# A change to a kernel

A Trainium2 kernel in raw Bass. Each change is traced through the code before it is run; then its result is given, and at the end why.

## The inputs

The reference program's inputs, by name, type and shape:

~~~text
x: float32 [6250, 128]
src: int32 [106250]
dst: int32 [106250]
edge_attr_128: float32 [106250, 128]
L0_gnn_phm_rule: float32 [4, 4, 4]
L0_gnn_W: float32 [4, 32, 32]
L0_gnn_bias: float32 [128]
L0_gnn_beta: float32 []
L1_gnn_W: float32 [128, 128]
L1_gnn_a: float32 [64]
~~~

## The kernel

This version passes the check below. Parts that the changes do not touch are left out, as marked.

~~~python
import concourse.bass as bass
from concourse import mybir
from contextlib import ExitStack
F32 = mybir.dt.float32
BF16 = mybir.dt.bfloat16
I32 = mybir.dt.int32
ALU = mybir.AluOpType
ACT = mybir.ActivationFunctionType
P = 128
def sweep(eng, count, unroll, stages, reach=2):
    def static_step(s):
        for lag, stage in stages:
            if 0 <= s - lag < count:
                stage(s - lag, (s - lag) % unroll, (s - lag) // unroll)
    turns = (count - 1) // unroll
    first = -(-(max(lag for lag, _ in stages) + reach) // unroll)
    for s in range(first * unroll):
        static_step(s)
    with eng.Fori(first, turns) as i:
        for u in range(unroll):
            for lag, stage in stages:
                stage(i * unroll + (u - lag), (u - lag) % unroll, i if u >= lag else i - 1)
    for s in range(turns * unroll, count + max(lag for lag, _ in stages)):
        static_step(s)
def apart(eng):
    eng.nop(nofuse=True)
def later(item, n):
    return not isinstance(item, int) or item >= n
def gnn_kernel(nc, x_in, src_in, dst_in, ea_in, rule_in, w0_in, bias_in, beta_in, w1_in, a_in, out):
    N, D = x_in.shape
    E = src_in.shape[0]
    PH = rule_in.shape[0]
    DB = D // PH
    HD = a_in.shape[0] // 2
    H = D // HD
    GB = 4
    GE = GB * P
    RING = 8
    NG = -(-E // (GE * RING)) * RING
    NB = NG * GB
    CT = -(-NB // P)
    FULL = E // P
    NT = -(-N // P)
    LAST = N - (NT - 1) * P
    NBAT = -(-NT // GB)
    assert NT % GB == 1 and (NT // GB) % 2 == 0 and NG % RING == 0
    TW = D + 2 * H
    BIG = 2.0 ** 126
    NOWHERE = -100000
    EPS = 1e-5
# ... lines 51 to 56 stand in the diff
        def sb(name, shape, dt=F32):
            return ctx.enter_context(nc.sbuf_tensor(name, shape, dt))
        def sem(name):
            return ctx.enter_context(nc.semaphore(name))
        def sems(name, n):
            return [sem(f"{name}{i}") for i in range(n)]
        h_dram = nc.dram_tensor("h_dram", [N, D], F32, kind="Internal").ap()
        wx_dram = nc.dram_tensor("wx_dram", [N + WIN, TW], F32, kind="Internal").ap()
        flag_dram = nc.dram_tensor("flag_dram", [NB * P + P], BF16, kind="Internal").ap()
        blk_dram = nc.dram_tensor("blk_dram", [2, CT * P], I32, kind="Internal").ap()
        ident = sb("ident", [P, P])
        iota_i = sb("iota_i", [P, P], I32)
        iota_f = sb("iota_f", [P, P])
# ... lines 70 to 75 stand in the diff
        beta = sb("beta", [P, 1])
        bias_row = sb("bias_row", [1, D])
# ... lines 78 to 82 left out
        w1_aug = sb("w1_aug", [P, TW])
# ... lines 84 to 89 left out
        packed = sb("packed", [1, CT * P // GB], I32)
        part = sb("part", [1, CT * P // GB], I32)
# ... lines 92 to 115 stand in the diff
        flags = sb("flags", [P, 2, HALF * GE + 1], BF16)
        window = sb("window", [P, RING, GB, H])
        score = sb("score", [P, 2, GE])
        run_max = sb("run_max", [P, 2, GE])
        seg_max = sb("seg_max", [P, 2, GE])
        diff = sb("diff", [P, 2, GE])
        drop = sb("drop", [P, RING])
        scale = sb("scale", [P, RING])
# ... lines 124 to 127 left out
        onehotT = sb("onehotT", [P, 2, GE])
# ... lines 129 to 142 stand in the diff
        base_found = sem("base_found")
        key_rows = sem("key_rows")
        src_rows = sem("src_rows")
        table_T = sem("table_T")
        table_out = sem("table_out")
# ... lines 148 to 152 left out
        a_made = sem("a_made")
# ... lines 154 to 176 stand in the diff
        fin_out = sem("fin_out")
        out_stored = sems("out_stored", 2)
        def layer_sems(k):
            return dict(
                listed=sems(f"listed{k}_", 2),
                flagged=sems(f"flagged{k}_", 2),
                loaded=sems(f"loaded{k}_", RING),
# ... lines 184 to 199 left out
                merged=sem(f"merged{k}"),
                factored=sem(f"factored{k}"),
# ... lines 202 to 214 stand in the diff
        def offsets(eng, g):
            word = eng.value_load(packed[0:1, bass.ds(g, 1)], min_val=0, max_val=(WIN - P) * (1 + OFF + OFF * OFF))
# ... lines 217 to 219 left out
        @block.sync
# ... lines 221 to 233 stand in the diff
            for flat, tile in ((dst_in, dst_i), (src_in, src_i)):
# ... lines 235 to 239 left out
            sp.dma_start(prev_i[0:1, 0, 1:P], dst_in[0:P - 1].rearrange("(a e) -> a e", a=1)).then_inc(edges_in, 16)
            sp.dma_start(prev_i[1:P, 0, :], rows(dst_in, P - 1, P - 1)).then_inc(edges_in, 16)
            sp.dma_start(prev_i[:, 1:ct, :], dst_in[P * P - 1:ct * P * P - 1].rearrange("(t c e) -> c t e", c=P, e=P)
                         ).then_inc(edges_in, 16)
# ... lines 244 to 249 stand in the diff
            for i in range(PH):
# ... lines 251 to 255 left out
            for h in range(H):
                with nc.allow_non_contiguous_dma(reason="a vector of 32 numbers onto partitions"):
# ... lines 258 to 264 stand in the diff
                    sp.dma_start(h_dram[bass.ds(b * GE, GE), :].rearrange("(t p) d -> p t d", p=P),
                                 hn[:, u, :, :]).then_inc(h_stored[u], 16)
            sweep(sp, NBAT, 2, [(0, store_h)])
            sp.wait_ge(const_ready, 1)
# ... lines 269 to 314 left out
            sp.wait_ge(table_out, 2 * CT)
# ... lines 316 to 319 left out
            sweep_edges(sp, [(0, load0), (1, flags0)])
# ... lines 321 to 333 stand in the diff
                    load_lists(g, s, use, L1)
                if later(g, RING):
# ... lines 336 to 338 left out
                for b in range(GB):
                    sp.dma_start(window[:, s, b, :], wx_dram[bass.ds(first + offset[b], P), D + H:TW]).then_inc(L1["windowed"][s], 16)
# ... lines 341 to 360 left out
        def _(pool):
            pool.memset(dst_i[:, CT - 1, :], NOWHERE).then_inc(pads_in, 1)
            pool.memset(prev_i[:, :, :], NOWHERE).then_inc(pads_in, 1)
            pool.memset(src_i[:, CT - 1, :], 0).then_inc(pads_in, 1)
            pool.memset(ident[:, :], 0.0).then_inc(self_pool, 1)
# ... lines 366 to 413 stand in the diff
                base = sum(loads0(q) for q in range(s, min(g, NG) if isinstance(g, int) else 0, RING))
                want = 16 * (base + loads0(g)) if isinstance(g, int) else 16 * (use + 1)
# ... lines 416 to 418 left out
                for b in range(GB):
                    pool.indirect_dma_start(msg[:, s, b, 0:D], None, h_dram,
# ... lines 421 to 429 stand in the diff
                    pool.wait_ge(L1["multiplied"], g - (RING - 1))
                apart(pool)
                for b in range(GB):
                    pool.indirect_dma_start(msg[:, s, b, :], None, wx_dram,
# ... lines 434 to 466 stand in the diff
                if isinstance(g, int) and g == 0:
                    if read_out is not None:
                        act.wait_ge(read_out, 2 * NBAT)
                    act.activation(acc[:, :, 0:WIN], sums[:, par, :, :], ACT.Copy).then_inc(k["merged"], 1)
# ... lines 471 to 475 left out
                act.activation(carried[:, :], acc[:, :, bass.ds(node, 1)].rearrange("p k a -> p (k a)"), ACT.Copy,
                               scale=scale[:, s:s + 1]).then_inc(k["acts"], 1)
                act.wait_ge(k["acts"], g)
                apart(act)
                act.activation(acc[:, 0, bass.ds(node, 1)], sums[:, par, 0, 0:1], ACT.Identity,
                               bias=carried[:, 0:1])
                act.activation(acc[:, 1, bass.ds(node, 1)], sums[:, par, 1, 0:1], ACT.Identity,
                               bias=carried[:, 1:2])
                act.activation(acc[:, :, bass.ds(node + 1, WIN - 1)], sums[:, par, :, 1:WIN], ACT.Copy
# ... lines 485 to 491 stand in the diff
                    act.wait_ge(L0["shifted"], g - 1)
                act.activation(score[:, s % 2, :], bank[s % 2][:, :], ACT.Copy, scale=beta[:, 0:1]
                               ).then_inc(L0["scored"], 1)
            def weigh0(g, s, use):
# ... lines 496 to 501 left out
                act.activation(scale[:, s:s + 1], drop[:, s:s + 1], ACT.Exp).then_inc(L0["factored"], 1)
            def merge0(g, s, use):
                merge(g, s, use, L0, None)
# ... lines 505 to 535 stand in the diff
                    act.wait_ge(L1["summed"], g - (WGT - 1))
                act.activation(wgt[:, s % WGT, :, :].rearrange("p b (h d) -> p (b h) d", h=H),
                               logit_d[:, s % 2, :].rearrange("p (k a) -> p k a", a=1).to_broadcast([P, GB * H, HD]),
                               ACT.Exp).then_inc(L1["weighed"], 1)
                act.activation(scale[:, s:s + 1], bank[3][:, 64 + s:65 + s], ACT.Exp).then_inc(L1["factored"], 1)
            def spread1(g, s, use):
# ... lines 542 to 544 left out
                act.activation(onehotT[:, s % 2, :], bank[0][:, :], ACT.Copy).then_inc(L1["spread"], 1)
            def merge1(g, s, use):
# ... lines 547 to 588 stand in the diff
            dve.wait_ge(base_found, 1)
            link(dve.tensor_tensor(start_f[:, :, 0], dst_f[:, :, 0], bank[0][:, 0:CT], ALU.subtract))
# ... lines 591 to 595 left out
            link(dve.tensor_tensor(start_f[:, :, :], dst_i[:, :, :], prev_i[:, :, :], ALU.not_equal))
# ... lines 597 to 611 stand in the diff
            link(dve.tensor_tensor(packed[:, :], packed[:, :], off_b[:, :, 2], ALU.bitwise_or))
            link(dve.tensor_scalar(part[:, :], packed[:, :], 9, None, ALU.logical_shift_left))
# ... lines 614 to 622 left out
            for j in range(2):
                ins = dve.tensor_scalar(a_heads[:, j * H:(j + 1) * H], head_mask[:, :], a_col[:, j:j + 1], None, ALU.mult)
# ... lines 625 to 676 left out
            def one_hot0(g, s, use):
# ... lines 678 to 696 stand in the diff
                rows = LAST if last else P
                dve.wait_ge(mid_out, b + 1)
# ... lines 699 to 709 stand in the diff
                dve.wait_ge(L1["gathered"][s], 64 * (use + 1))
# ... lines 711 to 713 left out
                dve.tensor_tensor(logit_v[:, :].rearrange("p (b h) -> p b h", h=H),
                                  bank[2][:, 0:GB * H].rearrange("p (b h) -> p b h", h=H),
                                  msg[:, s, :, D:D + H], ALU.add).then_inc(L1["logits"], 1)
# ... lines 717 to 722 left out
            def shift1(g, s, use):
                dve.wait_ge(L1["unturned"], g + 1)
                if later(g, 2):
                    dve.wait_ge(L1["weighed"], g - 1)
                dve.tensor_tensor(logit_d[:, s % 2, :], logit[:, s % WGT, :], bank[3][:, 0:GB * H], ALU.subtract
                                  ).then_inc(L1["shifted"], 1)
# ... lines 729 to 746 stand in the diff
                if later(b, 2):
# ... lines 748 to 754 stand in the diff
            pe.wait_ge(setup_dve, 1)
            pe.matmul(bank[0][:, 0:CT], group_pick[:, :], dst_f[:, :, 0], start=True, stop=True).then_inc(base_found, 1)
            pe.wait_ge(src_rows, 1)
            pe.wait_ge(key_rows, 1)
            for t in range(CT):
                if t:
                    pe.wait_ge(table_out, 2 * t - 1)
# ... lines 762 to 805 left out
            def layer_out(b, u, use):
                last = isinstance(b, int) and b == NBAT - 1
# ... lines 808 to 810 left out
                elif b == 0:
                    pe.wait_ge(L0["merged"], NG)
                for t in range(1 if last else GB):
                    rows = LAST if last else P
                    where = sums[0:rows, u, 0, t * D:(t + 1) * D]
                    pe.matmul(where, aggT[:, u, t * P:t * P + rows], phm[:, :, :].rearrange("p j b -> p (j b)"),
                              start=True, stop=False, skip_group_check=True)
# ... lines 818 to 844 stand in the diff
                    pe.wait_ge(L1["spread"], g)
                for b in range(GB):
                    ins = pe.transpose(bank[0][:, b * P:(b + 1) * P], onehot[:, s, b, :], ident[:, :])
                ins.then_inc(L1["onehotsT"], 1)
            def targets1(g, s, use):
# ... lines 850 to 853 left out
                for b in range(GB):
                    ins = pe.matmul(bank[2][:, b * H:(b + 1) * H], onehotT[:, s % 2, b * P:(b + 1) * P], window[:, s, b, :],
# ... lines 856 to 864 left out
            def unturn1(g, s, use):
# ... lines 866 to 871 left out
                for b in range(GB):
                    ins = pe.transpose(bank[3][:, b * H:(b + 1) * H], seg_max[0:H, s % 2, b * P:(b + 1) * P], ident[0:H, 0:H])
                ins.then_inc(L1["unturned"], 1)
            def sums1(g, s, use):
                segment_sums(g, s, use, L1, None)
# ... lines 877 to 888 stand in the diff
# ... lines 889 to 906 left out
~~~

## The check

Each version is built for the chip and then run in the instruction-level simulator with its race detector on. The run must end, and the outputs must be finite and agree with the reference within bounds. A version can fail by a data race, a semaphore race, a deadlock, NaN or inf, wrong values, a read of memory that it has not written, or a refusal by the build. The simulator fills memory that was never written with NaN and refuses most reads of bytes that still belong to an earlier tile. The race detector takes semaphore waits and drains, with what follows from them, as order. Queue order serves between TensorE's matmuls and transposes, except in the row-tile case below; on another engine it does not order a compute instruction's write after an earlier compute instruction's read, whatever the distance. It also counts as data races, when nothing orders them, two engines on one PSUM bank and 32-partition quadrant, reads included; two matmuls from different row tiles of one tiling mode into one bank and quadrant; and two Pool instructions in which different Q7 cores both read or both write the same 16 partitions, the cores being counted from each operand's start partition. A wait on an engine's compute instruction covers its earlier compute instructions. Most reads of SBUF or PSUM bytes last written under another tensor's name are refused, padding included.

## Change 1, to the kernel above

~~~diff
--- before.py
+++ after.py
@@ -51,6 +51,7 @@
     WIN = GE
     HALF = RING // 2
     OFF = 512
+    WXB = 4
     WGT = 4
     ctx = ExitStack()
     with ctx:
@@ -70,6 +71,7 @@
         group_pick = sb("group_pick", [P, P])
         head_mask = sb("head_mask", [P, H])
         head_spread = sb("head_spread", [H, D])
+        head_pick = sb("head_pick", [P, H])
         ones_row = sb("ones_row", [1, P])
         junk = sb("junk", [1, 1])
         zero_row = sb("zero_row", [1, WIN], BF16)
@@ -92,24 +94,23 @@
         meta = sb("meta", [P, CT * P // GB, 2 * GB], I32)
         nodes = sb("nodes", [P, NT, D])
         hn = sb("hn", [P, 2, GB, D])
+        hn_row = hn[:, :, :, :].rearrange("p u t d -> p u (t d)")
         hT = sb("hT", [P, 2, GE])
-        stats = sb("stats", [P, 2, GB, 6])
-        mv = sb("mv", [P, 2, GB, 2])
-        rstd = sb("rstd", [P, 2, GB])
-        shift = sb("shift", [P, 2, GB])
-        log_var = sb("log_var", [P, 2, GB])
-        eps = sb("eps", [P, 1])
+        stats = sb("stats", [P, NT, 6])
+        mean_2 = sb("mean_2", [P, NT])
+        spread_v = sb("spread_v", [P, NT])
+        newton = sb("newton", [P, NT])
+        norm = sb("norm", [P, 2, NT])
+        norm_b = sb("norm_b", [P, 2, 2, GB])
         inv = sb("inv", [P, GE])
+        inv_head = sb("inv_head", [P, GB * H])
         aggT = sb("aggT", [P, 2, GE])
-        wx = sb("wx", [P, 2, GB, TW])
         pos = sb("pos", [P, 2, GE])
         elu_e = sb("elu_e", [P, 2, GE])
         fin = sb("fin", [P, 2, GE])
         def over(buffer):
             flat = buffer[:, :, :] if len(buffer.shape) == 3 else buffer[:, :, :, :].rearrange("p a b c -> p a (b c)")
             return flat.rearrange("p a b -> p (a b)")[:, 0:CT * P].rearrange("p (t e) -> p t e", e=P)
-        dst_i, prev_i, src_i = (over(b).bitcast(I32) for b in (pos, elu_e, fin))
-        dst_f, src_f, start_f = (over(b) for b in (aggT, hT, wx))
         acc = sb("acc", [P, 2, N + WIN])
         msg = sb("msg", [P, RING, GB, TW])
         meta_g = sb("meta_g", [P, RING, 2 * GB], I32)
@@ -129,14 +130,17 @@
         logit_v = sb("logit_v", [P, GB * H])
         logit = sb("logit", [P, WGT, GB * H])
         logit_d = sb("logit_d", [P, 2, GB * H])
+        dst_i, prev_i, src_i = (over(b).bitcast(I32) for b in (pos, elu_e, fin))
+        dst_f, src_f, start_f = (over(b) for b in (aggT, hT, seg_max))
         sums = ctx.enter_context(nc.psum_tensor("sums", [P, 2, 2, WIN], F32))
         bank = [ctx.enter_context(nc.psum_tensor(f"bank{i}", [P, GE], F32)) for i in range(4)]
+        LDX = 5
         const_ready = sem("const_ready")
         self_pool = sem("self_pool")
         pads_in = sem("pads_in")
         edges_in = sem("edges_in")
         weights_in = sem("weights_in")
-        x_loaded = sem("x_loaded")
+        x_loaded = sems("x_loaded", LDX)
         node_pad = sem("node_pad")
         setup_dve = sem("setup_dve")
         picks_asked = sem("picks_asked")
@@ -154,23 +158,28 @@
         aug_psum = sem("aug_psum")
         aug_ready = sem("aug_ready")
         phm_ready = sem("phm_ready")
-        ln0_stats = sem("ln0_stats")
-        ln0_h = sem("ln0_h")
+        measured = sem("measured")
+        normed = sem("normed")
+        ln0_numbers = sem("ln0_numbers")
+        ln0_h = sems("ln0_h", 2)
+        ln0_part = sem("ln0_part")
         ln0_sum = sem("ln0_sum")
         h_stored = sems("h_stored", 2)
-        self_ln = sem("self_ln")
         mid_agg = sem("mid_agg")
         mid_out = sem("mid_out")
-        mid_stats = sem("mid_stats")
+        mid_numbers = sem("mid_numbers")
         mid_h = sem("mid_h")
         mid_hT_psum = sem("mid_hT_psum")
         mid_hT = sem("mid_hT")
         mid_wx_psum = sem("mid_wx_psum")
         mid_wx = sem("mid_wx")
-        wx_stored = sems("wx_stored", 2)
+        wx_stored = sems("wx_stored", WXB)
         pads_stored = sem("pads_stored")
-        fin_agg = sem("fin_agg")
+        fin_num = sem("fin_num")
+        fin_den = sem("fin_den")
         fin_psum = sem("fin_psum")
+        fin_inv = sem("fin_inv")
+        fin_y = sem("fin_y")
         fin_neg = sem("fin_neg")
         fin_exp = sem("fin_exp")
         fin_pos = sem("fin_pos")
@@ -202,13 +211,10 @@
                 acts=sem(f"acts{k}"),
             )
         L0, L1 = layer_sems(0), layer_sems(1)
-        LDX = 5
         NE_DMA = 9
         W_DMA = 3 + 2 * PH + H
         self_res = sem("self_res")
         packed_ready = sem("packed_ready")
-        ln0_numbers, mid_numbers, steps0, steps1, ln0_rstd, mid_rstd, eps_set = (
-            sem(n) for n in ("ln0_numbers", "mid_numbers", "steps0", "steps1", "ln0_rstd", "mid_rstd", "eps_set"))
         def sweep_edges(eng, stages):
             sweep(eng, NG, RING, stages, reach=RING)
         block = ctx.enter_context(nc.Block())
@@ -221,13 +227,6 @@
         def _(sp):
             def rows(flat, lo, n):
                 return flat[lo:lo + n * P].rearrange("(c e) -> c e", e=P)
-            step = (NT - 1) // (LDX - 1)
-            for k in range(LDX - 1):
-                sp.dma_start(nodes[:, k * step:(k + 1) * step, :],
-                             x_in[k * step * P:(k + 1) * step * P, :].rearrange("(t p) d -> p t d", p=P)
-                             ).then_inc(x_loaded, 16)
-            sp.wait_ge(node_pad, 1)
-            sp.dma_start(nodes[0:LAST, NT - 1, :], x_in[(NT - 1) * P:N, :]).then_inc(x_loaded, 16)
             sp.wait_ge(pads_in, 3)
             ct = CT - 1
             tail = FULL - ct * P
@@ -244,6 +243,13 @@
             sp.dma_start(prev_i[0:tail, ct, :], rows(dst_in, ct * P * P - 1, tail)).then_inc(edges_in, 16)
             sp.dma_start(prev_i[tail:tail + 1, ct, 0:E - FULL * P + 1],
                          dst_in[FULL * P - 1:E].rearrange("(a e) -> a e", a=1)).then_inc(edges_in, 16)
+            step = (NT - 1) // (LDX - 1)
+            for k in range(LDX - 1):
+                sp.dma_start(nodes[:, k * step:(k + 1) * step, :],
+                             x_in[k * step * P:(k + 1) * step * P, :].rearrange("(t p) d -> p t d", p=P)
+                             ).then_inc(x_loaded[k], 16)
+            sp.wait_ge(node_pad, 1)
+            sp.dma_start(nodes[0:LAST, NT - 1, :], x_in[(NT - 1) * P:N, :]).then_inc(x_loaded[LDX - 1], 16)
             sp.dma_start(w1[:, :], w1_in).then_inc(weights_in, 16)
             sp.dma_start(bias_row[:, :], bias_in.rearrange("(a d) -> a d", a=1)).then_inc(weights_in, 16)
             sp.dma_start(beta[:, :], beta_in.rearrange("(a d) -> a d", a=1).to_broadcast([P, 1])).then_inc(weights_in, 16)
@@ -258,7 +264,7 @@
                     sp.dma_start(a_col[h * HD:(h + 1) * HD, :], a_in.rearrange("(k d) -> d k", k=2)
                                  ).then_inc(weights_in, 16)
             def store_h(b, u, use):
-                sp.wait_ge(ln0_h, b + 1)
+                sp.wait_ge(ln0_h[u], use + 1)
                 if isinstance(b, int) and b == NBAT - 1:
                     sp.dma_start(h_dram[b * GE:N, :], hn[0:LAST, u, 0, :]).then_inc(h_stored[u], 16)
                 else:
@@ -321,13 +327,13 @@
             def store_wx(b, u, use):
                 sp.wait_ge(mid_wx, 2 * b + 2)
                 if isinstance(b, int) and b == NBAT - 1:
-                    sp.dma_start(wx_dram[b * GE:N, :], wx[0:LAST, u, 0, :]).then_inc(wx_stored[u], 16)
+                    sp.dma_start(wx_dram[b * GE:N, :], msg[0:LAST, u, 0, :]).then_inc(wx_stored[u], 16)
                 else:
                     sp.dma_start(wx_dram[bass.ds(b * GE, GE), :].rearrange("(t p) d -> p t d", p=P),
-                                 wx[:, u, :, :]).then_inc(wx_stored[u], 16)
-            sweep(sp, NBAT, 2, [(0, store_wx)])
-            for u in range(2):
-                sp.wait_ge(wx_stored[u], 16 * ((NBAT + 1 - u) // 2))
+                                 msg[:, u, :, :]).then_inc(wx_stored[u], 16)
+            sweep(sp, NBAT, WXB, [(0, store_wx)])
+            for u in range(WXB):
+                sp.wait_ge(wx_stored[u], 16 * ((NBAT - 1 - u) // WXB + 1))
             sp.wait_ge(packed_ready, 1)
             def load1(g, s, use):
                 if s % HALF == 0:
@@ -366,48 +372,51 @@
             pool.memset(group_pick[:, :], 0.0).then_inc(self_pool, 1)
             pool.memset(head_mask[:, :], 1.0).then_inc(self_pool, 1)
             pool.memset(head_spread[:, :], 1.0).then_inc(self_pool, 1)
-            pool.wait_ge(self_pool, 4)
+            pool.memset(head_pick[:, :], 0.0).then_inc(self_pool, 1)
+            pool.wait_ge(self_pool, 5)
             pool.affine_select(out=ident[:, :], in_=ident[:, :], pattern=[[-1, P]], compare_op=ALU.not_equal,
                                fill=1.0, base=0, channel_multiplier=1).then_inc(self_pool, 1)
             pool.affine_select(out=group_pick[:, :].rearrange("p (g b) -> p g b", b=GB),
                                in_=group_pick[:, :].rearrange("p (g b) -> p g b", b=GB),
                                pattern=[[-GB, P // GB], [0, GB]], compare_op=ALU.not_equal,
                                fill=1.0, base=0, channel_multiplier=1).then_inc(self_pool, 1)
+            pool.affine_select(out=head_pick[:, :], in_=head_pick[:, :], pattern=[[-HD, H]], compare_op=ALU.not_equal,
+                               fill=1.0, base=0, channel_multiplier=1).then_inc(self_pool, 1)
             pool.affine_select(out=head_mask[:, :], in_=head_mask[:, :], pattern=[[-HD, H]], compare_op=ALU.is_ge,
                                fill=0.0, base=0, channel_multiplier=1).then_inc(self_pool, 1)
             pool.affine_select(out=head_spread[:, :], in_=head_spread[:, :], pattern=[[1, D]], compare_op=ALU.is_ge,
                                fill=0.0, base=0, channel_multiplier=-HD).then_inc(self_pool, 1)
-            pool.wait_ge(self_pool, 8)
+            pool.wait_ge(self_pool, 10)
             pool.affine_select(out=head_mask[:, :], in_=head_mask[:, :], pattern=[[HD, H]], compare_op=ALU.is_ge,
                                fill=0.0, base=HD - 1, channel_multiplier=-1).then_inc(self_pool, 1)
             pool.affine_select(out=head_spread[:, :], in_=head_spread[:, :], pattern=[[-1, D]], compare_op=ALU.is_ge,
                                fill=0.0, base=HD - 1, channel_multiplier=HD).then_inc(self_pool, 1)
             pool.iota(iota_i[:, :], pattern=[[1, P]], base=0, channel_multiplier=0).then_inc(self_pool, 1)
-            pool.wait_ge(self_pool, 11)
+            pool.wait_ge(self_pool, 13)
             pool.tensor_copy(iota_f[:, :], iota_i[:, :]).then_inc(self_pool, 1)
             pool.memset(ones_row[:, :], 1.0).then_inc(self_pool, 1)
             pool.memset(zero_row[:, :], 0.0).then_inc(self_pool, 1)
             pool.memset(msg[:, :, :, :], 0.0).then_inc(self_pool, 1)
-            pool.wait_ge(self_pool, 15)
+            pool.wait_ge(self_pool, 17)
             pool.memset(junk[:, :], 0.0).then_inc(const_ready, 1)
-            def norm_shift(b, u, inverted, steps, done):
+            def batch_numbers(b, u, done):
                 n = 1 if isinstance(b, int) and b == NBAT - 1 else GB
-                pool.wait_ge(inverted, 2 * b + 2)
                 apart(pool)
-                pool.tensor_tensor(shift[:, u, 0:n], mv[:, u, 0:n, 0], rstd[:, u, 0:n], ALU.mult).then_inc(steps, 1)
-                pool.wait_ge(steps, b + 1)
-                apart(pool)
-                pool.tensor_scalar(shift[:, u, 0:n], shift[:, u, 0:n], -1.0, None, ALU.mult).then_inc(done, 1)
-            def shift0(b, u, use):
-                norm_shift(b, u, ln0_rstd, steps0, ln0_numbers)
+                pool.tensor_copy(norm_b[:, u, :, 0:n], norm[:, :, bass.ds(b * GB, n)]).then_inc(done, 1)
+            def numbers0(b, u, use):
+                if later(b, 2):
+                    pool.wait_ge(ln0_h[u], use)
+                batch_numbers(b, u, ln0_numbers)
             def residual(b, u, use):
-                pool.wait_ge(ln0_h, b + 1)
-                apart(pool)
-                last = isinstance(b, int) and b == NBAT - 1
-                t = GB if not last else 1
-                tiles = nodes[:, bass.ds(b * GB, t), :] if not last else nodes[:, b * GB:b * GB + 1, :]
-                pool.tensor_tensor(tiles, tiles, hn[:, u, 0:t, :], ALU.add).then_inc(ln0_sum, 1)
-            sweep(pool, NBAT, 2, [(0, shift0), (1, residual)])
+                if u == 0:
+                    pool.wait_ge(ln0_h[0], use + 1)
+                    apart(pool)
+                    last = isinstance(b, int) and b == NBAT - 1
+                    t = GB if not last else 1
+                    tiles = nodes[:, bass.ds(b * GB, t), :] if not last else nodes[:, b * GB:b * GB + 1, :]
+                    pool.tensor_tensor(tiles, tiles, hn[:, u, 0:t, :], ALU.add).then_inc(ln0_sum, 1)
+            pool.wait_ge(normed, 1)
+            sweep(pool, NBAT, 2, [(0, numbers0), (2, residual)])
             for u in range(2):
                 pool.wait_ge(h_stored[u], 16 * ((NBAT + 1 - u) // 2))
             def gather0(g, s, use):
@@ -421,9 +430,12 @@
                                             bass.IndirectOffsetOnAxis(ap=meta_g[:, s, b:b + 1], axis=0),
                                             compute_op=ALU.add).then_inc(L0["gathered"][s], 16)
             sweep_edges(pool, [(0, gather0)])
-            def shift1(b, u, use):
-                norm_shift(b, u, mid_rstd, steps1, mid_numbers)
-            sweep(pool, NBAT, 2, [(0, shift1)])
+            def numbers1(b, u, use):
+                if later(b, 2):
+                    pool.wait_ge(mid_h, b - 1)
+                batch_numbers(b, u, mid_numbers)
+            pool.wait_ge(normed, 2)
+            sweep(pool, NBAT, 2, [(0, numbers1)])
             def gather1(g, s, use):
                 pool.wait_ge(L1["listed"][s // HALF], 16 * (use + 1))
                 if later(g, RING):
@@ -434,33 +446,37 @@
                                             bass.IndirectOffsetOnAxis(ap=meta_g[:, s, b:b + 1], axis=0)
                                             ).then_inc(L1["gathered"][s], 16)
             sweep_edges(pool, [(0, gather1)])
+            def denominators(b, u, use):
+                if later(b, 2):
+                    pool.wait_ge(fin_psum, b - 1)
+                apart(pool)
+                w = LAST if isinstance(b, int) and b == NBAT - 1 else GE
+                pool.tensor_copy(hT[:, u, 0:w], acc[:, 1, bass.ds(b * GE, w)]).then_inc(fin_den, 1)
+            pool.wait_ge(L1["merged"], NG)
+            sweep(pool, NBAT, 2, [(0, denominators)])
         @block.scalar
         def _(act):
-            def inverse_deviation(b, u, measured, used, steps):
-                n = 1 if isinstance(b, int) and b == NBAT - 1 else GB
-                act.wait_ge(measured, b + 1)
-                if later(b, 2):
-                    act.wait_ge(used, b - 1)
-                act.activation(log_var[:, u, 0:n], mv[:, u, 0:n, 1], ACT.Ln, bias=eps[:, 0:1]).then_inc(steps, 1)
-                act.wait_ge(steps, 2 * b + 1)
-                act.activation(rstd[:, u, 0:n], log_var[:, u, 0:n], ACT.Exp, scale=-0.5).then_inc(steps, 1)
-            def dev0(b, u, use):
-                inverse_deviation(b, u, ln0_stats, ln0_h, ln0_rstd)
-            def dev1(b, u, use):
-                inverse_deviation(b, u, mid_stats, mid_h, mid_rstd)
             def h0(b, u, use):
-                act.wait_ge(ln0_numbers, b + 1)
-                if later(b, 2):
-                    act.wait_ge(h_stored[u], 16 * use)
-                    act.wait_ge(ln0_sum, b - 1)
-                apart(act)
-                last = isinstance(b, int) and b == NBAT - 1
-                for t in range(1 if last else GB):
-                    ins = act.activation(hn[:, u, t, :], nodes[:, bass.ds(b * GB + t, 1), :].rearrange("p a d -> p (a d)"),
-                                         ACT.Relu, bias=shift[:, u, t:t + 1], scale=rstd[:, u, t:t + 1])
-                ins.then_inc(ln0_h, 1)
-            act.wait_ge(eps_set, 1)
-            sweep(act, NBAT, 2, [(0, dev0), (1, h0)])
+                if u == 0:
+                    act.wait_ge(ln0_numbers, b + 1)
+                    if later(b, 2):
+                        act.wait_ge(h_stored[0], 16 * use)
+                        act.wait_ge(ln0_sum, use)
+                    apart(act)
+                    for t in range(1 if isinstance(b, int) and b == NBAT - 1 else GB):
+                        ins = act.activation(hn[:, u, t, :], nodes[:, bass.ds(b * GB + t, 1), :].rearrange("p a d -> p (a d)"),
+                                             ACT.Relu, bias=norm_b[:, u, 1, t:t + 1], scale=norm_b[:, u, 0, t:t + 1])
+                    ins.then_inc(ln0_h[0], 1)
+            act.wait_ge(const_ready, 1)
+            meta_t = meta[:, :, :].rearrange("p (t g) k -> p t g k", t=CT)
+            for t in range(CT):
+                act.wait_ge(table_T, 2 * t + 1)
+                act.activation(meta_t[:, t, :, 0:GB], bank[2][:, 0:P].rearrange("p (g b) -> p g b", b=GB), ACT.Copy
+                               ).then_inc(table_out, 1)
+                act.wait_ge(table_T, 2 * t + 2)
+                act.activation(meta_t[:, t, :, GB:2 * GB].bitcast(F32), bank[3][:, 0:P].rearrange("p (g b) -> p g b", b=GB),
+                               ACT.Copy).then_inc(table_out, 1)
+            sweep(act, NBAT, 2, [(0, h0)])
             def merge(g, s, use, k, read_out):
                 par = s % 2
                 act.wait_ge(k["summed"], g + 1)
@@ -485,7 +501,6 @@
                                ).then_inc(k["merged"], 1)
             act.wait_ge(weights_in, 16 * W_DMA)
             act.wait_ge(blk_loaded, 16)
-            act.wait_ge(const_ready, 1)
             def score0(g, s, use):
                 act.wait_ge(L0["msgT"], g + 1)
                 if later(g, 2):
@@ -505,31 +520,14 @@
             sweep_edges(act, [(5, merge0), (0, score0), (2, weigh0)])
             def h1(b, u, use):
                 act.wait_ge(mid_numbers, b + 1)
-                last = isinstance(b, int) and b == NBAT - 1
                 if later(b, 2):
                     act.wait_ge(mid_hT_psum, b - 1)
                 apart(act)
-                for t in range(1 if last else GB):
+                for t in range(1 if isinstance(b, int) and b == NBAT - 1 else GB):
                     ins = act.activation(hn[:, u, t, :], nodes[:, bass.ds(b * GB + t, 1), :].rearrange("p a d -> p (a d)"),
-                                         ACT.Relu, bias=shift[:, u, t:t + 1], scale=rstd[:, u, t:t + 1])
+                                         ACT.Relu, bias=norm_b[:, u, 1, t:t + 1], scale=norm_b[:, u, 0, t:t + 1])
                 ins.then_inc(mid_h, 1)
-            def hT1(b, u, use):
-                act.wait_ge(mid_hT_psum, b + 1)
-                if later(b, 2):
-                    act.wait_ge(mid_wx_psum, b - 1)
-                w = P if isinstance(b, int) and b == NBAT - 1 else GE
-                act.activation(hT[:, u, 0:w], bank[1][:, 0:w], ACT.Copy).then_inc(mid_hT, 1)
-            def wx1(b, u, use):
-                act.wait_ge(mid_wx_psum, b + 1)
-                if later(b, 2):
-                    act.wait_ge(wx_stored[u], 16 * use)
-                last = isinstance(b, int) and b == NBAT - 1
-                t = 1 if last else GB
-                act.activation(wx[:, u, 0:t, 0:D], bank[2][:, 0:t * D].rearrange("p (t d) -> p t d", d=D), ACT.Copy
-                               ).then_inc(mid_wx, 1)
-                act.activation(wx[:, u, 0:t, D:TW], bank[3][:, 0:t * 2 * H].rearrange("p (t d) -> p t d", d=2 * H), ACT.Copy
-                               ).then_inc(mid_wx, 1)
-            sweep(act, NBAT, 2, [(1, dev1), (2, h1), (2, hT1), (2, wx1)])
+            sweep(act, NBAT, 2, [(0, h1)])
             def weigh1(g, s, use):
                 act.wait_ge(L1["shifted"], g + 1)
                 if later(g, WGT):
@@ -547,42 +545,52 @@
                 merge(g, s, use, L1, mid_agg)
             sweep_edges(act, [(5, weigh1), (1, spread1), (8, merge1)])
             def elu(b, u, use):
-                act.wait_ge(fin_psum, b + 1)
+                act.wait_ge(fin_y, b + 1)
                 if later(b, 2):
                     act.wait_ge(fin_out, b - 1)
-                last = isinstance(b, int) and b == NBAT - 1
-                w = D if last else GE
-                act.activation(elu_e[:, u, 0:w], bank[u][:, 0:w], ACT.Relu, scale=-1.0).then_inc(fin_neg, 1)
+                w = D if isinstance(b, int) and b == NBAT - 1 else GE
+                r = LAST if isinstance(b, int) and b == NBAT - 1 else P
+                act.activation(elu_e[0:r, u, 0:w], aggT[0:r, u, 0:w], ACT.Relu, scale=-1.0).then_inc(fin_neg, 1)
                 act.wait_ge(fin_neg, b + 1)
-                act.activation(elu_e[:, u, 0:w], elu_e[:, u, 0:w], ACT.Exp, scale=-1.0).then_inc(fin_exp, 1)
-            sweep(act, NBAT, 2, [(0, elu)])
+                act.activation(elu_e[0:r, u, 0:w], elu_e[0:r, u, 0:w], ACT.Exp, scale=-1.0).then_inc(fin_exp, 1)
+            def numerators(b, u, use):
+                if later(b, 2):
+                    act.wait_ge(fin_psum, b - 1)
+                apart(act)
+                w = LAST if isinstance(b, int) and b == NBAT - 1 else GE
+                act.activation(hn_row[:, u, 0:w], acc[:, 0, bass.ds(b * GE, w)], ACT.Copy).then_inc(fin_num, 1)
+            act.wait_ge(L1["merged"], NG)
+            sweep(act, NBAT, 2, [(1, elu), (0, numerators)])
         @block.vector
         def _(dve):
-            dve.memset(eps[:, :], EPS).then_inc(eps_set, 1)
             dve.memset(nodes[:, NT - 1, :], 0.0).then_inc(node_pad, 1)
             links = [0]
             def link(ins):
                 links[0] += 1
                 ins.then_inc(setup_dve, 1)
                 dve.wait_ge(setup_dve, links[0])
-            def moments(b, u, done, self_base):
-                last = isinstance(b, int) and b == NBAT - 1
-                n = 1 if last else GB
+            def statistics(b):
                 apart(dve)
-                for t in range(n):
-                    ins = dve.bn_stats(stats[:, u, t, :], nodes[:, bass.ds(b * GB + t, 1), :].rearrange("p a d -> p (a d)"))
-                ins.then_inc(self_ln, 1)
-                dve.wait_ge(self_ln, self_base + b + 1)
-                apart(dve)
-                for t in range(n):
-                    ins = dve.bn_aggr(mv[:, u, t, :], stats[:, u, t, :])
-                ins.then_inc(done, 1)
-            def norm0(b, u, use):
-                if later(b, 2):
-                    dve.wait_ge(ln0_h, b - 1)
-                moments(b, u, ln0_stats, 0)
-            dve.wait_ge(x_loaded, 16 * LDX)
-            sweep(dve, NBAT, 2, [(0, norm0)])
+                for t in range(1 if isinstance(b, int) and b == NBAT - 1 else GB):
+                    ins = dve.bn_stats(stats[:, bass.ds(b * GB + t, 1), :].rearrange("p a k -> p (a k)"),
+                                       nodes[:, bass.ds(b * GB + t, 1), :].rearrange("p a d -> p (a d)"))
+                ins.then_inc(measured, 1)
+            def norm_all_nodes():
+                y, t, v = norm[:, 0, :], newton[:, :], spread_v[:, :]
+                link(dve.tensor_tensor(t, stats[:, :, 1], stats[:, :, 4], ALU.subtract))
+                link(dve.scalar_tensor_tensor(y, t, 0.25, t, ALU.mult, ALU.mult))
+                link(dve.tensor_tensor(v, stats[:, :, 2], stats[:, :, 5], ALU.add))
+                link(dve.scalar_tensor_tensor(v, v, 1.0 / D, y, ALU.mult, ALU.add))
+                link(dve.tensor_tensor(mean_2[:, :], stats[:, :, 1], stats[:, :, 4], ALU.add))
+                link(dve.tensor_scalar(v, v, EPS, None, ALU.add))
+                link(dve.tensor_scalar(t.bitcast(I32), v.bitcast(I32), 1, None, ALU.logical_shift_right))
+                link(dve.tensor_scalar(y.bitcast(I32), t.bitcast(I32), -1, 0x5F3759DF, ALU.mult, ALU.add))
+                for step in range(4):
+                    link(dve.tensor_tensor(t, y, y, ALU.mult))
+                    link(dve.tensor_tensor(t, t, v, ALU.mult))
+                    link(dve.tensor_scalar(t, t, -0.5, 1.5, ALU.mult, ALU.add))
+                    link(dve.tensor_tensor(y, y, t, ALU.mult))
+                dve.scalar_tensor_tensor(norm[:, 1, :], mean_2[:, :], -0.5, y, ALU.mult, ALU.mult).then_inc(normed, 1)
             dve.wait_ge(edges_in, 16 * (NE_DMA + 2))
             link(dve.tensor_copy(dst_f[:, :, :], dst_i[:, :, :]))
             dve.tensor_copy(src_f[:, :, :], src_i[:, :, :]).then_inc(src_rows, 1)
@@ -597,15 +605,33 @@
             dve.tensor_scalar(flag_b[:, :, :], start_f[:, :, :], -BIG, None, ALU.mult).then_inc(flags_made, 1)
             dve.tensor_tensor(dst_f[:, :, :], dst_f[:, :, :], blk_f[:, :, 2:3].to_broadcast([P, CT, P]), ALU.subtract
                               ).then_inc(key_rows, 1)
-            dve.wait_ge(const_ready, 1)
-            meta_t = meta[:, :, :].rearrange("p (t g) k -> p t g k", t=CT)
-            for t in range(CT):
-                dve.wait_ge(table_T, 2 * t + 1)
-                dve.tensor_copy(meta_t[:, t, :, 0:GB], bank[2][:, 0:P].rearrange("p (g b) -> p g b", b=GB)
-                                ).then_inc(table_out, 1)
-                dve.wait_ge(table_T, 2 * t + 2)
-                dve.tensor_copy(meta_t[:, t, :, GB:2 * GB].bitcast(F32), bank[3][:, 0:P].rearrange("p (g b) -> p g b", b=GB)
-                                ).then_inc(table_out, 1)
+            per = (NT - 1) // (LDX - 1) // GB
+            for k in range(LDX - 1):
+                dve.wait_ge(x_loaded[k], 16)
+                with dve.Fori(k * per, (k + 1) * per) as b:
+                    statistics(b)
+            dve.wait_ge(x_loaded[LDX - 1], 16)
+            statistics(NBAT - 1)
+            dve.wait_ge(measured, NBAT)
+            norm_all_nodes()
+            def h0(b, u, use):
+                if u == 1:
+                    dve.wait_ge(ln0_numbers, b + 1)
+                    if later(b, 2):
+                        dve.wait_ge(h_stored[1], 16 * use)
+                        dve.wait_ge(ln0_part, 3 * use)
+                    apart(dve)
+                    for t in range(GB):
+                        ins = dve.tensor_scalar(run_max[:, 0, t * D:(t + 1) * D],
+                                                nodes[:, bass.ds(b * GB + t, 1), :].rearrange("p a d -> p (a d)"),
+                                                norm_b[:, u, 0, t:t + 1], norm_b[:, u, 1, t:t + 1], ALU.mult, ALU.add)
+                    ins.then_inc(ln0_part, 1)
+                    dve.wait_ge(ln0_part, 3 * use + 1)
+                    lnx = run_max[:, 0, :].rearrange("p (t d) -> p t d", d=D)
+                    dve.tensor_scalar(hn[:, u, :, :], lnx, 0.0, None, ALU.max).then_inc(ln0_h[1], 1)
+                    tiles = nodes[:, bass.ds(b * GB, GB), :]
+                    dve.scalar_tensor_tensor(tiles, lnx, 0.0, tiles, ALU.max, ALU.add).then_inc(ln0_part, 2)
+            sweep(dve, NBAT, 2, [(0, h0)])
             dve.wait_ge(blk_loaded, 16)
             off_b = blk_row[0:1, 0, :].rearrange("a (g b) -> a g b", b=GB)
             link(dve.tensor_scalar(packed[:, :], off_b[:, :, 3], 9, None, ALU.logical_shift_left))
@@ -678,19 +704,17 @@
                 one_hot(g, s, use, L0)
             sweep_edges(dve, [(0, one_hot0), (1, maxima0), (3, products0)])
             dve.wait_ge(L0["merged"], NG)
-            def average(b, u, use, k_sem, used):
+            def average0(b, u, use):
                 last = isinstance(b, int) and b == NBAT - 1
                 w = LAST if last else GE
                 cols = bass.ds(b * GE, w)
                 if later(b, 1):
-                    dve.wait_ge(k_sem, 2 * b)
-                if later(b, 2):
-                    dve.wait_ge(used, b - 1)
-                dve.reciprocal(inv[:, 0:w], acc[:, 1, cols]).then_inc(k_sem, 1)
-                dve.wait_ge(k_sem, 2 * b + 1)
-                dve.tensor_tensor(aggT[:, u, 0:w], acc[:, 0, cols], inv[:, 0:w], ALU.mult).then_inc(k_sem, 1)
-            def average0(b, u, use):
-                average(b, u, use, mid_agg, mid_out)
+                    dve.wait_ge(mid_agg, 2 * b)
+                if later(b, 2):
+                    dve.wait_ge(mid_out, b - 1)
+                dve.reciprocal(inv[:, 0:w], acc[:, 1, cols]).then_inc(mid_agg, 1)
+                dve.wait_ge(mid_agg, 2 * b + 1)
+                dve.tensor_tensor(aggT[:, u, 0:w], acc[:, 0, cols], inv[:, 0:w], ALU.mult).then_inc(mid_agg, 1)
             def finish0(b, u, use):
                 last = isinstance(b, int) and b == NBAT - 1
                 t = 1 if last else GB
@@ -699,11 +723,28 @@
                 tiles = nodes[0:rows, b * GB:b * GB + 1, :] if last else nodes[:, bass.ds(b * GB, GB), :]
                 dve.tensor_tensor(tiles, tiles, sums[0:rows, u, 0, 0:t * D].rearrange("p (t d) -> p t d", d=D), ALU.add
                                   ).then_inc(self_res, 1)
-                if later(b, 2):
-                    dve.wait_ge(mid_h, b - 1)
                 dve.wait_ge(self_res, b + 1)
-                moments(b, u, mid_stats, NBAT)
+                statistics(b)
+            dve.wait_ge(ln0_sum, (NBAT + 1) // 2)
             sweep(dve, NBAT, 2, [(1, finish0), (0, average0)])
+            dve.wait_ge(measured, 2 * NBAT)
+            norm_all_nodes()
+            def hT1(b, u, use):
+                dve.wait_ge(mid_hT_psum, b + 1)
+                if later(b, 2):
+                    dve.wait_ge(mid_wx_psum, b - 1)
+                w = P if isinstance(b, int) and b == NBAT - 1 else GE
+                dve.tensor_copy(hT[:, u % 2, 0:w], bank[u % 2][:, 0:w]).then_inc(mid_hT, 1)
+            def wx1(b, u, use):
+                dve.wait_ge(mid_wx_psum, b + 1)
+                if later(b, WXB):
+                    dve.wait_ge(wx_stored[u], 16 * use)
+                t = 1 if isinstance(b, int) and b == NBAT - 1 else GB
+                dve.tensor_copy(msg[:, u, 0:t, 0:D], bank[2 + u % 2][:, 0:t * D].rearrange("p (t d) -> p t d", d=D)
+                                ).then_inc(mid_wx, 1)
+                dve.tensor_copy(msg[:, u, 0:t, D:TW], sums[:, u % 2, 1, 0:t * 2 * H].rearrange("p (t d) -> p t d", d=2 * H)
+                                ).then_inc(mid_wx, 1)
+            sweep(dve, NBAT, WXB, [(1, hT1), (3, wx1)])
             def one_hot1(g, s, use):
                 one_hot(g, s, use, L1)
             def logits1(g, s, use):
@@ -729,18 +770,32 @@
             def products1(g, s, use):
                 products(g, s, use, L1)
             sweep_edges(dve, [(3, logits1), (5, shift1), (4, maxima1), (0, one_hot1), (6, products1)])
-            dve.wait_ge(L1["merged"], NG)
-            def average1(b, u, use):
-                average(b, u, use, fin_agg, fin_psum)
+            def divide(b, u, use):
+                last = isinstance(b, int) and b == NBAT - 1
+                t = 1 if last else GB
+                w, r = t * D, (LAST if last else P)
+                dve.wait_ge(fin_psum, b + 1)
+                if later(b, 1):
+                    dve.wait_ge(fin_y, b)
+                dve.reciprocal(inv_head[0:r, 0:t * H], bank[2 + u][0:r, 0:t * H]).then_inc(fin_inv, 1)
+                if later(b, 2):
+                    dve.wait_ge(fin_exp, b - 1)
+                    dve.wait_ge(fin_pos, b - 1)
+                dve.wait_ge(fin_inv, b + 1)
+                dve.tensor_tensor(aggT[0:r, u, 0:w].rearrange("p (k d) -> p k d", d=HD),
+                                  bank[u][0:r, 0:w].rearrange("p (k d) -> p k d", d=HD),
+                                  inv_head[0:r, 0:t * H].rearrange("p (k a) -> p k a", a=1).to_broadcast([r, t * H, HD]),
+                                  ALU.mult).then_inc(fin_y, 1)
             def finish1(b, u, use):
                 last = isinstance(b, int) and b == NBAT - 1
                 t = 1 if last else GB
-                w = t * D
-                dve.wait_ge(fin_neg, b + 1)
+                w, r = t * D, (LAST if last else P)
                 tiles = nodes[:, b * GB:b * GB + 1, :] if last else nodes[:, bass.ds(b * GB, GB), :]
-                r = LAST if last else P
+                if later(b, 2):
+                    dve.wait_ge(fin_out, b - 1)
+                dve.wait_ge(fin_y, b + 1)
                 dve.scalar_tensor_tensor(pos[0:r, u, 0:w].rearrange("p (t d) -> p t d", d=D),
-                                         bank[u][0:r, 0:w].rearrange("p (t d) -> p t d", d=D), 0.0, tiles[0:r],
+                                         aggT[0:r, u, 0:w].rearrange("p (t d) -> p t d", d=D), 0.0, tiles[0:r],
                                          ALU.max, ALU.add).then_inc(fin_pos, 1)
                 dve.wait_ge(fin_pos, b + 1)
                 dve.wait_ge(fin_exp, b + 1)
@@ -748,7 +803,7 @@
                     dve.wait_ge(out_stored[u], 16 * use)
                 dve.scalar_tensor_tensor(fin[0:r, u, 0:w], elu_e[0:r, u, 0:w], -1.0, pos[0:r, u, 0:w], ALU.add, ALU.add
                                          ).then_inc(fin_out, 1)
-            sweep(dve, NBAT, 2, [(0, average1), (1, finish1)])
+            sweep(dve, NBAT, 2, [(1, finish1), (0, divide)])
         @block.tensor
         def _(pe):
             pe.wait_ge(const_ready, 1)
@@ -818,27 +873,28 @@
                     ins = pe.matmul(where, ones_row[0:1, 0:rows], bias_row[0:1, :], start=False, stop=True,
                                     skip_group_check=True)
                 ins.then_inc(mid_out, 1)
+            sweep(pe, NBAT, 2, [(0, layer_out)])
+            def turn_h(b, u, use):
+                pe.wait_ge(mid_h, b + 1)
+                if later(b, 2):
+                    pe.wait_ge(mid_hT, b - 1)
+                for t in range(1 if isinstance(b, int) and b == NBAT - 1 else GB):
+                    ins = pe.transpose(bank[u][:, t * P:(t + 1) * P], hn[:, u, t, :], ident[:, :])
+                ins.then_inc(mid_hT_psum, 1)
             def layer_in(b, u, use):
-                last = isinstance(b, int) and b == NBAT - 1
-                n = 1 if last else GB
-                pe.wait_ge(mid_h, b + 1)
-                if later(b, 1):
-                    pe.wait_ge(mid_hT, b)
-                for t in range(n):
-                    ins = pe.transpose(bank[1][:, t * P:(t + 1) * P], hn[:, u, t, :], ident[:, :])
-                ins.then_inc(mid_hT_psum, 1)
                 pe.wait_ge(mid_hT, b + 1)
-                if later(b, 1):
-                    pe.wait_ge(mid_wx, 2 * b)
-                for t in range(n):
-                    pe.matmul(bank[2][:, t * D:(t + 1) * D], hT[:, u, t * P:(t + 1) * P], w1_aug[:, 0:D],
+                if later(b, 2):
+                    pe.wait_ge(mid_wx, 2 * b - 2)
+                elif isinstance(b, int) and b == 0:
+                    pe.wait_ge(self_res, NBAT)
+                for t in range(1 if isinstance(b, int) and b == NBAT - 1 else GB):
+                    pe.matmul(bank[2 + u][:, t * D:(t + 1) * D], hT[:, u, t * P:(t + 1) * P], w1_aug[:, 0:D],
                               start=True, stop=True)
-                    ins = pe.matmul(bank[3][:, t * 2 * H:(t + 1) * 2 * H], hT[:, u, t * P:(t + 1) * P], w1_aug[:, D:TW],
+                    ins = pe.matmul(sums[:, u, 1, t * 2 * H:(t + 1) * 2 * H], hT[:, u, t * P:(t + 1) * P], w1_aug[:, D:TW],
                                     start=True, stop=True)
                 ins.then_inc(mid_wx_psum, 1)
-            sweep(pe, NBAT, 2, [(0, layer_out), (2, layer_in)])
+            sweep(pe, NBAT, 2, [(1, turn_h), (2, layer_in)])
             pe.wait_ge(mid_wx, 2 * NBAT)
-            pe.wait_ge(mid_stats, NBAT)
             def onehotT1(g, s, use):
                 pe.wait_ge(L1["onehots"], g + 1)
                 if later(g, 1):
@@ -877,12 +933,15 @@
             sweep_edges(pe, [(4, turn1), (1, onehotT1), (7, sums1), (2, targets1), (4, unturn1)])
             def turn_out(b, u, use):
                 last = isinstance(b, int) and b == NBAT - 1
-                pe.wait_ge(fin_agg, 2 * b + 2)
-                if later(b, 2):
-                    pe.wait_ge(fin_pos, b - 1)
-                    pe.wait_ge(fin_neg, b - 1)
+                pe.wait_ge(fin_num, b + 1)
+                pe.wait_ge(fin_den, b + 1)
+                if later(b, 2):
+                    pe.wait_ge(fin_y, b - 1)
+                r = LAST if last else P
                 for t in range(1 if last else GB):
-                    ins = pe.transpose(bank[u][0:P, t * D:(t + 1) * D], aggT[:, u, t * P:(t + 1) * P], ident[:, :])
+                    pe.transpose(bank[u][0:r, t * D:(t + 1) * D], hn_row[:, u, t * P:t * P + r], ident[:, :])
+                    ins = pe.matmul(bank[2 + u][0:r, t * H:(t + 1) * H], hT[:, u, t * P:t * P + r], head_pick[:, :],
+                                    start=True, stop=True)
                 ins.then_inc(fin_psum, 1)
             sweep(pe, NBAT, 2, [(0, turn_out)])
 _INS = ["x", "src", "dst", "edge_attr_128", "L0_gnn_phm_rule", "L0_gnn_W", "L0_gnn_bias", "L0_gnn_beta",
~~~

### Trace

1. Hunks in order.
- Constants WXB=4, LDX=5; new `head_pick`, `hn_row` (view of `hn`), whole-graph `stats`, `mean_2`, `spread_v`, `newton`, `norm`, `norm_b`, `inv_head`; `wx` removed; `start_f` now lies over `seg_max`.
- Semaphores: `x_loaded` x5, `ln0_h` x2, `wx_stored` x4, `measured`, `normed`, `ln0_part`, `fin_num/den/inv/y`.
- SP: node loads follow the edge loads; `store_h` waits per slot; `store_wx` reads `msg` slots 0..3.
- Pool: `head_pick` setup, `numbers0/1` into `norm_b`, `residual` for even batches, `denominators` into `hT`.
- ACT: meta copies from bank[2], bank[3]; `h0` for even batches; `hT1`, `wx1` leave; `elu` reads `aggT`; `numerators` into `hn_row`.
- DVE: `statistics`, `norm_all_nodes`, `h0` for odd batches via `run_max[:, 0]`, `hT1`, `wx1`, `divide`, `finish1`.
- PE: `turn_h` to bank[u], `layer_in` to bank[2+u] and `sums[:, u, 1]`, `turn_out` to bank[u], bank[2+u].

2. Pool setup counts: ident, group_pick, head_mask, head_spread, head_pick give 5; four selects after give 5+5=10 (ident, group_pick, head_pick, head_mask, head_spread: five selects); two selects and iota 13; four more 17. Waits 5, 10, 13, 17 match.

3. Newton seed. `tensor_scalar(y.bitcast(I32), t.bitcast(I32), -1, 0x5F3759DF, mult, add)` runs in fp32; the Trainium skill, "VectorE: DVE Perf Modes", says integers are exact only below 2^24. Near 1.06e9 the rounding is 64 to 128 units of mantissa, about 1e-5 relative, and four Newton steps remove it. Variance: 0.25(m1-m4)^2 + (s2+s5)/D is right if fields 2 and 5 are count times variance of two halves; the Trainium skill does not say. Shift = -0.5(m1+m4)·y = -mean·rstd, used as bias with y as scale: consistent.

4. Same-engine neighbours in `norm_all_nodes`: every step is a `link`. The last, `normed`, is unlinked; it reads `mean_2` and y. The second call rewrites `mean_2` and `norm` much later, after DVE waited `ln0_numbers`, which follows `normed` through Pool. Pool's last read of `norm` is b=NBAT-1 (even); DVE's `ln0_sum >= (NBAT+1)//2` follows `ln0_h[0]` of that batch, which follows its `ln0_numbers`. Ordered. The second `statistics` rewrites `stats`, whose readers were linked.

5. Layer-0 even batches. `norm_b` slot 0: Pool b=2 waits `ln0_h[0] >= 1`. ACT b=2 waits `h_stored[0] >= 16` and `ln0_sum >= 1`. Pool order: numbers0(0), (1), numbers0(2), residual(0): numbers0(2) needs only ACT batch 0, no cycle. `ln0_sum` totals (NBAT+1)//2 since NBAT is odd.

6. Layer-0 odd batches. `ln0_part` goes +1 then +2. Use 0: wait 1, count reaches 3. Use 1: wait 3, affine gives 4, wait 4. Each waited value is a boundary. Does the rewrite of `run_max[:, 0]` race the `ALU.max` read that increments `ln0_h[1]`? The wait on 3·use is on the later scalar_tensor_tensor, which covers earlier DVE instructions. After the last odd batch the `packed` links wait on later DVE instructions, so `tiles` and `run_max` are settled before `maxima0` and `finish0`.

7. `start_f` over `seg_max`, `dst_f` over `aggT`: views of the same tensor, so the name holds. DVE links after the setup cover its reads before `seg_max` is written in the edge sweep.

8. Bank[2]/bank[3] table copies keep `table_T`/`table_out` counts; ACT's `const_ready` wait moved earlier on the same queue and still precedes `score0`.

9. Middle phase. `hn` rewritten by `h1`: `mid_numbers` follows `normed` 2, after `L0["merged"]`, after the gathers that waited `h_stored`. `turn_h` bank[u]: b=2 waits `mid_hT >= 1`. `layer_in` b=2 waits `mid_wx >= 2`, both copies of batch 0. `sums[:, u, 1]` is its own 2 KiB bank (WIN=512 fp32). `hT[:, u%2]` rewrite waits `mid_wx_psum >= b-1`. PE step s: turn_h(s-1), layer_in(s-2); DVE step s: hT1(s-1), wx1(s-3). hT1(2) needs layer_in(0) (PE step 2, needs hT1(0) only); layer_in(2) at step 4 needs wx1(0) at DVE step 3, which needs only layer_in(0) after hT1(2). No cycle.

10. `msg` as staging. `wx1` writes slots 0..3 after `L0["merged"] >= NG`, so layer-0 use is over; reuse waits `wx_stored[u] >= 16*use`. Does `gather1` overwrite `msg[:, s]` while `store_wx` reads it? `gather1` waits `L1["listed"]`, raised by `load_lists` in `load1`, issued by SP after the waits on all `wx_stored[u]`. With NBAT=13: u=0 gives 16·4 (b=0,4,8,12), u=1 gives 16·3. Correct; the inside of `load_lists` is left out. Last batch copies all 128 rows; tile NT-1 padding was zeroed by `node_pad`, variance EPS, finite.

11. Final phase, PE. `fin_num`, `fin_den` before reading; bank[u] and bank[2+u] reuse waits `fin_y >= b-1`, whose product followed the reciprocal through `fin_inv`. First use follows `L1["merged"] >= NG` through ACT and Pool. `head_pick` has ones at p = HD·h, so the matmul picks partition 32h of the denominators: [r, H]. `hn_row`/`hT` rewrite waits `fin_psum >= b-1`. Last batch writes and reads `0:LAST` columns only.

12. Final phase, DVE and ACT. `inv_head` rewrite waits `fin_y >= b`. `aggT[u]` rewrite waits `fin_exp` and `fin_pos >= b-1`. `pos[u]` rewrite waits `fin_out >= b-1`; `elu_e` likewise. `divide` has one PSUM input only. Order: DVE finish1(0) needs `fin_exp 1`; ACT runs numerators(0), elu(0) needing `fin_y 1` from divide(0), issued before finish1(0). numerators(1) follows elu(0); divide(1) follows finish1(0). No cycle. Pool and ACT read different halves of `acc` in SBUF.

13. Removed waits. `pe.wait_ge(mid_stats, NBAT)` guarded `sums` against `finish0` reads; now `self_res >= NBAT` and `mid_wx` do. DVE's `const_ready` wait went with the table loop; DVE earlier waits `base_found`, raised by PE after `const_ready`. DVE's `L1["merged"]` wait is replaced by `fin_psum`. `read_out=mid_agg` still reaches 2·NBAT. `setup_dve` counts shift with more links, but PE's `setup_dve >= 1` is the first link, still before them; later users of that count are left out.

14. Dynamic loops. `statistics` in `dve.Fori` uses two register addresses per instruction, four instructions, behind `apart`. `later(b, 2)` with reach 2 and lag 2 gives first=2 turns static, so dynamic b ≥ 2; for WXB, first=ceil(5/4)=2, dynamic b ≥ 5 ≥ 4. The last batch stays static. Register limits are not stated. SBUF: `wx` (4352 B) leaves, the new tiles add a little; the total cannot be formed.

15. Weighing. No certain fault was found. The riskiest new access is `gather1` writing `msg` under the `store_wx` reads, closed by `sp.wait_ge(wx_stored[u], 16 * ((NBAT - 1 - u) // WXB + 1))` ahead of `load1`. Remaining doubts are the `bn_stats` field layout, the integer seed operands and register use. The version is expected to pass.

Verdict before the run: it passes the check (chance of passing: 62 in 100).

### Result

The version passed the check.

## Why change 1 passed

A near version failed with a data race:

~~~text
RaceCondition: Single-core race (core 0)
READ(nodes) without proper synchronization with prior op WRITE(nodes) which is Pool instruction #46, but this READ is only synchronized with Pool instructions through #45.
Prior Instruction I-2726 :  PL TensorTensor out=[dt.float32@nodes_set+6144:[[6272, 128], [1, 128]]] in=[dt.float32@nodes_set+6144:[[6272, 128], [1, 128]], dt.float32@hn_set:[[1024, 128], [1, 128]]] op=AluOpType.add  update:S[ln0_sum]++1
[cut]
~~~

From that version to this one (the hunks that bear on the fault; 4 others are left out):

~~~diff
--- before.py
+++ after.py
@@ -730,11 +726,8 @@
                 dve.wait_ge(self_res, b + 1)
                 statistics(b)
-            def moments0(b, u, use):
-                dve.wait_ge(measured, NBAT + b + 1)
-                ins = moments(b)
-                if isinstance(b, int) and b == NBAT - 1:
-                    link(ins)
-            sweep(dve, NBAT, 2, [(1, finish0), (2, moments0), (0, average0)])
-            norm_numbers()
+            dve.wait_ge(ln0_sum, (NBAT + 1) // 2)
+            sweep(dve, NBAT, 2, [(1, finish0), (0, average0)])
+            dve.wait_ge(measured, 2 * NBAT)
+            norm_all_nodes()
             def hT1(b, u, use):
                 dve.wait_ge(mid_hT_psum, b + 1)
~~~

The weakest point is the last `nodes` tile. Pool's `residual` now runs for even batches only and writes the last tile at b = NBAT-1. DVE's `finish0` later reads and rewrites it.

The message gives a row of 6272 = 49·128 and an offset of 6144, which is tile 48. So NT = 49 and NBAT = 13, and the write is the seventh `residual`. The reader is cut from the message and is likely `finish0` of batch 12.

The rule comes from the check as stated: a wait on an engine's compute instruction covers its earlier compute instructions. ACT's `act.wait_ge(ln0_sum, use)` reaches 6 at b = 12 and passes batches 0 to 10 to DVE through `L0["merged"]`. That is likely the message's #45. Pool's printed waits after the sweep are on `h_stored`. Its next printed compute, `numbers1`, waits `normed >= 2`, which follows every `finish0`. Instruction #46 was therefore uncovered.

`dve.wait_ge(ln0_sum, (NBAT + 1) // 2)` waits for 7 and closes it. The near version lacked that line.

In the original kernel, `finish0` waited `mid_h >= b - 1`. That followed `mid_numbers`, raised by a Pool instruction later than every `residual`. The change removed that wait.

On a chip. No chip run of this version is shown, and a pass in the simulator leaves that open.

The trace in hindsight. The forecast was right, but the trace missed the real risk. Steps 4 and 5 quoted the `ln0_sum` wait and counted its total, yet step 4 used it only to order reads of `norm`. No step set `residual`'s write of `nodes` against `finish0`, and step 15 named `msg` as riskiest.

Step 2's "four selects" is false: there are five, as its own bracket recounts. Step 9's "needs hT1(0) only" leaves out that `layer_in(0)` also waits `self_res >= NBAT`; DVE raises that count before `hT1(0)`, so no cycle follows.

Step 10 assumed NBAT = 13, which the message confirms. It rested on the left-out `load_lists`, and step 13 on left-out `setup_dve` users. Step 3 guessed the `bn_stats` layout. The pass settles that layout and the integer seed in the simulator only, and register use in the build.

To carry over. When a change regroups per-batch stages into whole-graph phases and drops a per-batch wait, check the last batch's in-place write on each engine: waits for the slot's previous use stop one use short, so a wait on the full count or on a later compute instruction of the writing engine, or an explicit drain of that engine followed by a waited signal, must precede the next reader.
